# A change to a kernel

A Trainium2 kernel in raw Bass. Each change is traced through the code before it is run; then its result is given, and at the end why.

## The inputs

From the reference program:

~~~python
kernel_name = 'mk_adaln_ffn_d1_seqx_r8_8eb6b4'
_drawn_inputs = setup_inputs
def setup_inputs(seed: int=0):
    np.random.seed(seed)
    _w = jnp.asarray
    def _rec_inputs():
        import jax
        import jax.numpy as jnp
        _rk = jax.random.key(seed)
        x = -0.0003929 + 0.9999 * jax.random.normal(jax.random.fold_in(_rk, 1), (2, 512, 128), jnp.float32)
        _lenS = 512 - jax.random.randint(jax.random.fold_in(_rk, 7), (2,), 0, max(1, 512 // 4) + 1, jnp.int32)
        _lenS2 = 512 - jax.random.randint(jax.random.fold_in(_rk, 8), (2,), 0, max(1, 512 // 4) + 1, jnp.int32)
        cond_1024 = 0.00513981 + 1.0024 * jax.random.normal(jax.random.fold_in(_rk, 11), (2, 128), jnp.float32)
        return (x, cond_1024)
    x, cond_1024 = _rec_inputs()
    def _L0_cond_setup():
        import jax, jax.numpy as jnp
        import numpy as np
        key = jax.random.key(seed)
        k1, k2, k3, k4 = jax.random.split(key, 4)
        B, L, D = (32, 64, 128)
        scale = 1.0 / np.sqrt(D)
        return {'x': jax.random.normal(k1, (B, L, D), dtype=jnp.float32), 'h0': jax.random.normal(k2, (B, D), dtype=jnp.float32), 'Wx': jax.random.normal(k3, (D, D), dtype=jnp.float32) * scale, 'Wh': jax.random.normal(k4, (D, D), dtype=jnp.float32) * scale}
    _L0_cond_all = _L0_cond_setup()
    _L0_cond_in = {k: v for k, v in _L0_cond_all.items() if k in ('Wx', 'Wh')}
    del _L0_cond_all
    def _L0_ffn_setup():
        import jax, jax.numpy as jnp
        import numpy as np
        DIM = 128
        NUM_EXPERTS = 8
        EXPERT_DIM = 384
        B, S = (1, 256)
        key = jax.random.key(seed)
        ks = jax.random.split(key, 7)
        sd = 0.02
        x = jax.random.normal(ks[0], (B, S, DIM), dtype=jnp.float32)
        Wr = jax.random.normal(ks[1], (DIM, NUM_EXPERTS), dtype=jnp.float32) * sd
        br = jnp.zeros((NUM_EXPERTS,), dtype=jnp.float32)
        W1 = jax.random.normal(ks[2], (NUM_EXPERTS, DIM, EXPERT_DIM), dtype=jnp.float32) * sd
        b1 = jnp.zeros((NUM_EXPERTS, EXPERT_DIM), dtype=jnp.float32)
        W2 = jax.random.normal(ks[3], (NUM_EXPERTS, EXPERT_DIM, DIM), dtype=jnp.float32) * sd
        b2 = jnp.zeros((NUM_EXPERTS, DIM), dtype=jnp.float32)
        return {'x': x, 'Wr': Wr, 'br': br, 'W1': W1, 'b1': b1, 'W2': W2, 'b2': b2}
    _L0_ffn_all = _L0_ffn_setup()
    _L0_ffn_in = {k: v for k, v in _L0_ffn_all.items() if k in ('Wr', 'br', 'W1', 'b1', 'W2', 'b2')}
    del _L0_ffn_all
    return {'x': x, 'cond_1024': cond_1024, 'L0_cond_Wx': _L0_cond_in['Wx'], 'L0_cond_Wh': _L0_cond_in['Wh'], 'L0_ffn_Wr': _L0_ffn_in['Wr'], 'L0_ffn_br': _L0_ffn_in['br'], 'L0_ffn_W1': _L0_ffn_in['W1'], 'L0_ffn_b1': _L0_ffn_in['b1'], 'L0_ffn_W2': _L0_ffn_in['W2'], 'L0_ffn_b2': _L0_ffn_in['b2']}
def setup_inputs(seed=0):
    import zlib
    import numpy as np
    out = dict(_drawn_inputs(seed))
    spreads = {'L0_ffn_br': (0.0, 0.1), 'L0_ffn_b1': (0.0, 0.399), 'L0_ffn_b2': (0.0, 0.1)}
    factors = {'cond_1024': 8.0}
    for name, (base, spread) in spreads.items():
        noise = np.random.default_rng([zlib.crc32(name.encode()), seed]).standard_normal(out[name].shape)
        drawn = base * np.exp(spread * noise) if base else spread * noise
        out[name] = jnp.asarray(drawn.astype(out[name].dtype))
    for name, factor in factors.items():
        out[name] = (out[name] * factor).astype(out[name].dtype)
    return out
~~~

## The kernel

This version passes the check below. Lines that stand in the diff are not repeated here, as marked.

~~~python
import concourse.bass as bass
from concourse import mybir
from concourse.alu_op_type import AluOpType as ALU
# ... lines 4 to 17 stand in the diff
        def sb(name, shape, dt=F32):
            return ctx.enter_context(nc.sbuf_tensor(name, shape, dt))
        def ps(name, shape, dt=F32):
            return ctx.enter_context(nc.psum_tensor(name, shape, dt))
        def sem(name):
            return ctx.enter_context(nc.semaphore(name))
        x_sb = sb("x_sb", [N, NCH, D])
        cond_sb = sb("cond_sb", [B, D])
        Wx_sb = sb("Wx_sb", [D, D])
        Wh_sb = sb("Wh_sb", [D, D])
# ... lines 28 to 55 stand in the diff
        cond_loaded = sem("cond_loaded")
        wx_loaded = sem("wx_loaded")
        wh_loaded = sem("wh_loaded")
# ... lines 59 to 270 stand in the diff
def kernel(**inputs):
    import numpy as _np
    import concourse.bacc as _bacc
    from concourse import mybir as _mybir
    from concourse.bass_utils import run_bass_kernel_spmd as _run
    nc = _bacc.Bacc("TRN2", target_bir_lowering=False, num_devices=1)
    arrays, args = {}, []
    for name in _INS:
        a = _np.ascontiguousarray(inputs[name])
        arrays[f"in_{name}_dram"] = a
        args.append(nc.dram_tensor(f"in_{name}_dram", a.shape, _mybir.dt.from_np(a.dtype), kind="ExternalInput").ap())
    for i, (shape, dtype) in enumerate(_OUTS):
        dt = _mybir.dt.from_np(_np.dtype(dtype))
        args.append(nc.dram_tensor(f"out_{i}_dram", shape, dt, kind="ExternalOutput").ap())
    build(nc, *args)
    r = _run(nc, [arrays], core_ids=[0])
    got = tuple(r.results[0][f"out_{i}_dram"] for i in range(len(_OUTS)))
    return got[0]
~~~

## The check

Each version is built for the chip and then run in the instruction-level simulator with its race detector on. The run must end, and the outputs must be finite and agree with the reference within bounds. A version can fail by a data race, a semaphore race, a deadlock, NaN or inf, wrong values, a read of memory that it has not written, or a refusal by the build. The simulator fills memory that was never written with NaN and refuses most reads of bytes that still belong to an earlier tile. The race detector takes semaphore waits and drains, with what follows from them, as order. Queue order serves between TensorE's matmuls and transposes, except in the row-tile case below; on another engine it does not order a compute instruction's write after an earlier compute instruction's read, whatever the distance. It also counts as data races, when nothing orders them, two engines on one PSUM bank and 32-partition quadrant, reads included; two matmuls from different row tiles of one tiling mode into one bank and quadrant; and two Pool instructions in which different Q7 cores both read or both write the same 16 partitions, the cores being counted from each operand's start partition. A wait on an engine's compute instruction covers its earlier compute instructions. Most reads of SBUF or PSUM bytes last written under another tensor's name are refused, padding included.

## Change 1, to the kernel above

~~~diff
--- before.py
+++ after.py
@@ -4,14 +4,29 @@
 from contextlib import ExitStack
 F32 = mybir.dt.float32
 BF16 = mybir.dt.bfloat16
+F16 = mybir.dt.float16
 ACT = mybir.ActivationFunctionType
-AX = mybir.AxisListType
 B, T, D = 2, 512, 128
 E, H = 8, 384
 KB = H // 128
-C = 64
+C = 32
 N = B * C
 NCH = T // C
+UP = 2.0 ** 10
+S_MASK = 2
+S_HM = S_MASK + 2
+S_MM = S_HM + 2
+PER = 2
+MM1 = KB * E + KB
+MM2 = KB * E + 1
+S_GELU = [S_MM + ((k + 1) * (E + 1) - 1) // PER + 1 for k in range(KB)]
+S_TURN, S_STORE = 1, 2
+S_XT, S_XP = 3, 4
+S_XT0, S_XP0 = C - 6, C - 4
+S_W1 = 5
+assert S_W1 + 3 * E + 1 < C
+assert S_MM + (MM1 + MM2 - 1) // PER < C
+assert S_GELU[KB - 1] + 1 < S_MM + (MM1 + (KB - 1) * E) // PER
 def build(nc, x, cond, Wx, Wh, Wr, br, W1, b1, W2, b2, out):
     ctx = ExitStack()
     with ctx:
@@ -28,28 +43,56 @@
         Wr_sb = sb("Wr_sb", [D, E])
         br_sb = sb("br_sb", [N, E])
         W1_sb = sb("W1_sb", [D, E, H])
-        b1_sb = sb("b1_sb", [E, H])
         W2_sb = sb("W2_sb", [128, E, KB, D])
-        b2_sb = sb("b2_sb", [E, D])
+        b_sb = sb("b_sb", [128, H + D])
+        Wh_up = sb("Wh_up", [D, D])
+        Wh_rest = sb("Wh_rest", [D, D])
+        Wh_part = sb("Wh_part", [D, 3, D], BF16)
+        Wh_16 = sb("Wh_16", [D, D], F16)
+        Wr_up = sb("Wr_up", [D, E])
+        Wr_rest = sb("Wr_rest", [D, E])
+        Wr_part = sb("Wr_part", [D, 3, E], BF16)
+        Wr_16 = sb("Wr_16", [D, E], F16)
+        br_up = sb("br_up", [N, E])
+        W1_rest = sb("W1_rest", [D, E, H])
+        W1_part = sb("W1_part", [D, 3, E, H], BF16)
+        W1_16 = sb("W1_16", [D, E, H], F16)
+        W2_rest = sb("W2_rest", [128, E, KB, D])
+        W2_part = sb("W2_part", [128, 3, E, KB, D], BF16)
+        W2_16 = sb("W2_16", [128, E, KB, D], F16)
+        b_rest = sb("b_rest", [128, H + D])
+        b_part = sb("b_part", [128, H + D], BF16)
         ident = sb("ident", [128, 128])
         ident16 = sb("ident16", [128, 128], BF16)
         desc = sb("desc", [N, E])
-        xT = sb("xT", [D, NCH, N])
-        hT = sb("hT", [D, NCH + 1, B, C])
+        x_stage = sb("x_stage", [N, 2, D])
+        xT = sb("xT", [D, 2, N])
+        h0_up = sb("h0_up", [D, B])
+        hi = sb("hi", [D, 2, B, C], F16)
+        lo = sb("lo", [D, 2, B, C], F16)
+        extreme = sb("extreme", [128, 1 + KB])
         logit = sb("logit", [N, E])
-        top = sb("top", [N, 8])
+        top = sb("top", [N, 1])
         cand = sb("cand", [N, E])
         first = sb("first", [N, 1])
-        onehot = sb("onehot", [N, E], BF16)
-        onehotT = sb("onehotT", [E, N])
-        hm = sb("hm", [D, E, N])
+        onehot = sb("onehot", [128, 4, 32], BF16)
+        onehotT = sb("onehotT", [128, N], BF16)
+        mask_up = sb("mask_up", [128, E, N], F16)
+        mask_one = sb("mask_one", [128, E, N], F16)
+        hm_hi = sb("hm_hi", [D, E, N], F16)
+        hm_lo = sb("hm_lo", [D, E, N], F16)
         g = sb("g", [128, KB, N])
-        gm = sb("gm", [128, KB, E, N])
-        y_sb = sb("y_sb", [N, NCH, D])
+        g_hi = sb("g_hi", [128, KB, N], F16)
+        g_lo = sb("g_lo", [128, KB, N], F16)
+        gm_hi = sb("gm_hi", [128, KB, E, N], F16)
+        gm_lo = sb("gm_lo", [128, KB, E, N], F16)
+        yT = sb("yT", [D, N])
+        y_sb = sb("y_sb", [N, 2, D])
         pre = ps("pre", [128, 2, 512])
+        state = ps("state", [128, 256, B])
         mask = ps("mask", [128, E, N])
         z = ps("z", [128, 2, 512])
-        y = ps("y", [128, 512])
+        y = ps("y", [128, 4, 128])
         small = ps("small", [128, 4, 128])
         x0_loaded = sem("x0_loaded")
         x_loaded = sem("x_loaded")
@@ -59,212 +102,418 @@
         wr_loaded = sem("wr_loaded")
         w1_loaded = sem("w1_loaded")
         w2_loaded = sem("w2_loaded")
+        w2_first_loaded = sem("w2_first_loaded")
+        b_loaded = sem("b_loaded")
         ident_zeroed = sem("ident_zeroed")
         ident_ready = sem("ident_ready")
         ident16_ready = sem("ident16_ready")
         desc_ready = sem("desc_ready")
+        pads_zeroed = sem("pads_zeroed")
+        x_staged = sem("x_staged")
         xT_made = sem("xT_made")
         xT_ready = sem("xT_ready")
+        projected = sem("projected")
         h0_made = sem("h0_made")
         h0_ready = sem("h0_ready")
+        wh_up_ready = sem("wh_up_ready")
+        wh_split = sem("wh_split")
+        wh_16_ready = sem("wh_16_ready")
+        wr_split = sem("wr_split")
+        b_split = sem("b_split")
+        w1_cast = sem("w1_cast")
+        w1_rest = sem("w1_rest")
+        w2_split = sem("w2_split")
         summed = sem("summed")
         h_ready = sem("h_ready")
+        lo_ready = sem("lo_ready")
         logits_made = sem("logits_made")
         route_step = sem("route_step")
         onehot_ready = sem("onehot_ready")
         onehotT_made = sem("onehotT_made")
         onehotT_ready = sem("onehotT_ready")
         mask_made = sem("mask_made")
+        mask_up_ready = sem("mask_up_ready")
+        mask_one_ready = sem("mask_one_ready")
         hm_ready = sem("hm_ready")
         z_made = sem("z_made")
         g_ready = sem("g_ready")
+        g_lo_ready = sem("g_lo_ready")
         gm_ready = sem("gm_ready")
         y_made = sem("y_made")
+        yT_ready = sem("yT_ready")
+        y_turned = sem("y_turned")
         y_ready = sem("y_ready")
-        stored = sem("stored")
+        stored = [sem(f"stored_{q}") for q in range(2)]
         block = ctx.enter_context(nc.Block())
-        S_MASK = 5
-        S_MM1 = 9
-        S_MM2 = S_MM1 + KB * (E + 1) + 1
-        R = 5
-        def state(t):
-            k = t + C
-            return hT[:, k // C, :, k % C]
-        def pre_of(t):
-            return pre[:, t // C % 2, t % C:t % C + C + 1:C]
+        def columns(buf, q, s):
+            if buf is pre:
+                return pre[:, q, s:s + C + 1:C]
+            return buf[:, q, :, s]
+        def before(q, s):
+            return (q, s - 1) if s else (1 - q, C - 1)
         @block.sync
         def _(sp):
             for b in range(B):
                 sp.dma_start(x_sb[b * C:(b + 1) * C, 0, :], x[b, 0:C, :]).then_inc(x0_loaded, 16)
-            sp.dma_start(Wh_sb[:, :], Wh).then_inc(wh_loaded, 16)
+            sp.dma_start(W1_sb[:, :, :], W1.rearrange("e d h -> d e h")).then_inc(w1_loaded, 16)
             for b in range(B):
                 sp.dma_start(x_sb[b * C:(b + 1) * C, 1:NCH, :],
                              x[b, C:T, :].rearrange("(c s) d -> s c d", s=C)).then_inc(x_loaded, 16)
-            sp.dma_start(W1_sb[:, :, :], W1.rearrange("e d h -> d e h")).then_inc(w1_loaded, 16)
-            sp.dma_start(b1_sb[:, :], b1).then_inc(w1_loaded, 16)
             sp.dma_start(W2_sb[:, :, :, :].rearrange("p e k d -> p (e k) d"),
                          W2.rearrange("e (k p) d -> p (e k) d", p=128)).then_inc(w2_loaded, 16)
-            sp.dma_start(b2_sb[:, :], b2).then_inc(w2_loaded, 16)
-            for c in range(NCH):
+            def store(c, q):
                 sp.wait_ge(y_ready, c + 1)
                 for b in range(B):
                     sp.dma_start(out[b, c * C:(c + 1) * C, :],
-                                 y_sb[b * C:(b + 1) * C, c, :]).then_inc(stored, 16)
-            sp.wait_ge(stored, 16 * B * NCH)
+                                 y_sb[b * C:(b + 1) * C, q, :]).then_inc(stored[q], 16)
+            for c in range(NCH):
+                store(c, c % 2)
+            for q in range(2):
+                sp.wait_ge(stored[q], 16 * B * (NCH // 2))
         @block.gpsimd
         def _(pool):
+            def stage_x(c, q):
+                if c >= 2:
+                    pool.wait_ge(xT_made, c - 1)
+                nc.gpsimd.tensor_copy(x_stage[:, q, :], x_sb[:, c, :]).then_inc(x_staged, 1)
+            def split_w2(k):
+                w, rest = W2_sb[:, :, k, :], W2_rest[:, :, k, :]
+                nc.gpsimd.tensor_tensor(rest, w, W2_part[:, 0, :, k, :], ALU.subtract).then_inc(w2_split, 1)
+                nc.gpsimd.tensor_copy(W2_16[:, :, k, :], w).then_inc(w2_split, 1)
+                pool.wait_ge(w2_split, 4 * k + 1)
+                nc.gpsimd.tensor_copy(W2_part[:, 1, :, k, :], rest).then_inc(w2_split, 1)
+                pool.wait_ge(w2_split, 4 * k + 3)
+                nc.gpsimd.tensor_tensor(W2_part[:, 2, :, k, :], rest, W2_part[:, 1, :, k, :], ALU.subtract)\
+                  .then_inc(w2_split, 1)
             nc.gpsimd.memset(ident[:, :], 0.0).then_inc(ident_zeroed, 1)
+            nc.gpsimd.memset(b_sb[:, :], 0.0).then_inc(pads_zeroed, 1)
+            nc.gpsimd.memset(onehot[:, :, :], 0.0).then_inc(pads_zeroed, 1)
             pool.wait_ge(ident_zeroed, 1)
             nc.gpsimd.affine_select(out=ident[:, :], in_=ident[:, :], compare_op=ALU.not_equal, fill=1.0,
                                     base=0, pattern=[[-1, 128]], channel_multiplier=1).then_inc(ident_ready, 1)
+            pool.dma_start(Wr_sb[:, :], Wr).then_inc(wr_loaded, 16)
+            pool.dma_start(br_sb[:, :], br.rearrange("(o e) -> o e", o=1).to_broadcast([N, E])).then_inc(wr_loaded, 16)
+            pool.wait_ge(pads_zeroed, 2)
+            for i in range(3):
+                pool.dma_start(b_sb[32 * i:32 * i + E, 0:H], b1).then_inc(b_loaded, 16)
+                pool.dma_start(b_sb[32 * i:32 * i + E, H:H + D], b2).then_inc(b_loaded, 16)
+            pool.dma_start(W2_part[:, 0, :, :, :].rearrange("p e k d -> p (e k) d"),
+                           W2.rearrange("e (k p) d -> p (e k) d", p=128)).then_inc(w2_first_loaded, 16)
             for e in range(E):
                 last = nc.gpsimd.memset(desc[:, e:e + 1], float(E - e))
             last.then_inc(desc_ready, 1)
-        def hidden_gelu(act, c, k):
-            act.wait_ge(z_made, KB * c + k + 1)
-            nc.scalar.activation(g[:, k, :], z[:, k % 2, 0:N], ACT.Gelu).then_inc(g_ready, 1)
+            pool.wait_ge(x_loaded, 16 * B)
+            stage_x(1, 1)
+            pool.wait_ge(w2_loaded, 16)
+            pool.wait_ge(w2_first_loaded, 16)
+            split_w2(0)
+            stage_x(2, 0)
+            split_w2(1)
+            stage_x(3, 1)
+            split_w2(2)
+            for c in range(4, NCH):
+                stage_x(c, c % 2)
         @block.scalar
         def _(act):
+            def step(t, q, s):
+                act.wait_ge(summed, t + 1)
+                nc.scalar.activation(columns(hi, q, s), columns(pre, q, s), ACT.Tanh, scale=1 / UP)
+                nc.scalar.activation(state[:, 0, :], columns(pre, q, s), ACT.Tanh, scale=1 / UP).then_inc(h_ready, 1)
+            def ffn_slot(c, s):
+                if s == 0 and c > 0:
+                    take_y(c - 1)
+                if s == S_MASK + 1:
+                    act.wait_ge(mask_made, c + 1)
+                    nc.scalar.mul(mask_up[:, :, :], mask[:, :, :], UP).then_inc(mask_up_ready, 1)
+                for k in range(KB):
+                    if s == S_GELU[k]:
+                        act.wait_ge(z_made, KB * c + k + 1)
+                        nc.scalar.activation(g_hi[:, k, :], z[:, k % 2, 0:N], ACT.Gelu, scale=1 / UP)
+                        nc.scalar.activation(g[:, k, :], z[:, k % 2, 0:N], ACT.Gelu, scale=1 / UP)\
+                          .then_inc(g_ready, 1)
+            def take_y(c):
+                act.wait_ge(y_made, c + 1)
+                nc.scalar.mul(yT[:, :], y[:, 0, 0:N], 1 / UP).then_inc(yT_ready, 1)
+            def cast_w1(e, i):
+                if i == 0:
+                    nc.scalar.copy(W1_part[:, 0, e, :], W1_sb[:, e, :]).then_inc(w1_cast, 1)
+                elif i == 1:
+                    nc.scalar.copy(W1_16[:, e, :], W1_sb[:, e, :]).then_inc(w1_cast, 1)
+                else:
+                    act.wait_ge(w1_rest, 2 * e + 1)
+                    nc.scalar.copy(W1_part[:, 1, e, :], W1_rest[:, e, :]).then_inc(w1_cast, 1)
             act.dma_start(Wx_sb[:, :], Wx).then_inc(wx_loaded, 16)
+            act.dma_start(Wh_sb[:, :], Wh).then_inc(wh_loaded, 16)
             act.dma_start(cond_sb[:, :], cond).then_inc(cond_loaded, 16)
-            act.dma_start(Wr_sb[:, :], Wr).then_inc(wr_loaded, 16)
-            act.dma_start(br_sb[:, :], br.rearrange("(o e) -> o e", o=1).to_broadcast([N, E])).then_inc(wr_loaded, 16)
-            for t in range(T):
-                c, s = divmod(t, C)
-                act.wait_ge(summed, t + 1)
-                nc.scalar.activation(state(t), pre_of(t), ACT.Tanh).then_inc(h_ready, 1)
-                if c >= 1:
-                    k, r = divmod(s - 2 - S_MM1, E + 1)
-                    if r == E and 0 <= k < KB:
-                        hidden_gelu(act, c - 1, k)
-            for k in range(KB):
-                hidden_gelu(act, NCH - 1, k)
+            act.wait_ge(ident_ready, 1)
+            nc.scalar.activation(yT[:, 0:1], ident[:, 0:1], ACT.Gelu)
+            act.wait_ge(wh_loaded, 16)
+            nc.scalar.copy(Wh_16[:, :], Wh_sb[:, :]).then_inc(wh_16_ready, 1)
+            for c in range(NCH):
+                for s in range(C):
+                    step(c * C + s, c % 2, s)
+                    if c == 0:
+                        e, i = divmod(s - S_W1, 3)
+                        if 0 <= e < E:
+                            if e == 0 and i == 0:
+                                act.wait_ge(w1_loaded, 16)
+                            cast_w1(e, i)
+                    else:
+                        ffn_slot(c - 1, s)
+            for s in range(C):
+                ffn_slot(NCH - 1, s)
+            take_y(NCH - 1)
         @block.vector
         def _(dve):
+            def low_part(out, v, v_hi, by_product):
+                return nc.vector.tensor_tensor_reduce(out=out, in0=v, in1=v_hi, scale=UP, scalar=0.0,
+                                                      op0=ALU.subtract, op1=ALU.max, accum_out=extreme[:, by_product:by_product + 1])
+            def split_state(t, q, s):
+                dve.wait_ge(h_ready, t + 1)
+                low_part(columns(lo, q, s), state[:, 0, :], columns(hi, q, s), 0).then_inc(lo_ready, 1)
+            def ffn_slot(c, q, s):
+                chunk_hi = hi[:, q:q + 1, :, :].rearrange("p o b s -> p o (b s)").to_broadcast([D, E, N])
+                chunk_lo = lo[:, q:q + 1, :, :].rearrange("p o b s -> p o (b s)").to_broadcast([D, E, N])
+                if s == 0:
+                    dve.wait_ge(logits_made, c + 1)
+                    nc.vector.tensor_tensor_reduce(out=logit[:, :], in0=small[0:N, 0, 0:E], in1=br_up[:, :],
+                                                   scale=1.0, scalar=-3.0e38, op0=ALU.add, op1=ALU.max,
+                                                   accum_out=top[:, :]).then_inc(route_step, 1)
+                    dve.wait_ge(route_step, 3 * c + 1)
+                    nc.vector.scalar_tensor_tensor(cand[:, :], logit[:, :], top[:, 0:1], desc[:, :],
+                                                   ALU.is_equal, ALU.mult).then_inc(route_step, 1)
+                    dve.wait_ge(route_step, 3 * c + 2)
+                    nc.vector.tensor_reduce(first[:, :], cand[:, :], mybir.AxisListType.X, ALU.max)\
+                      .then_inc(route_step, 1)
+                elif s == 1:
+                    dve.wait_ge(route_step, 3 * c + 3)
+                    nc.vector.tensor_scalar(onehot[0:N, 0:3, 0:E],
+                                            cand[:, :].rearrange("p (o e) -> p o e", o=1).to_broadcast([N, 3, E]),
+                                            first[:, 0:1], None, ALU.is_equal).then_inc(onehot_ready, 1)
+                if s == S_STORE and c > 0:
+                    add_residual(c - 1, 1 - q)
+                if s == S_HM:
+                    dve.wait_ge(mask_up_ready, c + 1)
+                    nc.vector.tensor_tensor(hm_hi[:, :, :], mask_up[:, :, :], chunk_hi, ALU.mult).then_inc(hm_ready, 1)
+                    nc.vector.tensor_scalar(mask_one[:, :, :], mask_up[:, :, :], 1 / UP, None, ALU.mult)\
+                      .then_inc(mask_one_ready, 1)
+                elif s == S_HM + 1:
+                    dve.wait_ge(mask_one_ready, c + 1)
+                    nc.vector.tensor_tensor(hm_lo[:, :, :], mask_one[:, :, :], chunk_lo, ALU.mult).then_inc(hm_ready, 1)
+                elif s == S_HM + 2:
+                    dve.wait_ge(onehotT_made, c + 1)
+                    nc.vector.tensor_scalar(onehotT[:, :], small[:, 1, 0:N], UP, None, ALU.mult)\
+                      .then_inc(onehotT_ready, 1)
+                for k in range(KB):
+                    if s == S_GELU[k]:
+                        dve.wait_ge(g_ready, KB * c + k + 1)
+                        low_part(g_lo[:, k, :], g[:, k, :], g_hi[:, k, :], 1 + k).then_inc(g_lo_ready, 1)
+                        nc.vector.tensor_tensor(gm_hi[:, k, :, :], mask_up[:, :, :],
+                                                g_hi[:, k:k + 1, :].to_broadcast([128, E, N]), ALU.mult)\
+                          .then_inc(gm_ready, 1)
+                    elif s == S_GELU[k] + 1:
+                        dve.wait_ge(g_lo_ready, KB * c + k + 1)
+                        nc.vector.tensor_tensor(gm_lo[:, k, :, :], mask_one[:, :, :],
+                                                g_lo[:, k:k + 1, :].to_broadcast([128, E, N]), ALU.mult)\
+                          .then_inc(gm_ready, 1)
+            def add_residual(c, q):
+                dve.wait_ge(y_turned, c + 1)
+                if c >= 2:
+                    dve.wait_ge(stored[q], 16 * B * (c // 2))
+                nc.vector.tensor_tensor(y_sb[:, q, :], y[0:N, 1, :], x_sb[:, c, :], ALU.add).then_inc(y_ready, 1)
+            def take_xT(c, q):
+                dve.wait_ge(xT_made, c + 1)
+                nc.vector.tensor_scalar(xT[:, q, :], y[:, 2, 0:N], UP, None, ALU.mult).then_inc(xT_ready, 1)
+            def split_w1(e, i):
+                if i == 1:
+                    dve.wait_ge(w1_cast, 3 * e + 1)
+                    nc.vector.tensor_tensor(W1_rest[:, e, :], W1_sb[:, e, :], W1_part[:, 0, e, :], ALU.subtract)\
+                      .then_inc(w1_rest, 1)
+                elif i == 3:
+                    dve.wait_ge(w1_cast, 3 * e + 3)
+                    nc.vector.tensor_tensor(W1_part[:, 2, e, :], W1_rest[:, e, :], W1_part[:, 1, e, :], ALU.subtract)\
+                      .then_inc(w1_rest, 1)
             dve.wait_ge(ident_ready, 1)
             nc.vector.tensor_copy(ident16[:, :], ident[:, :]).then_inc(ident16_ready, 1)
+            take_xT(0, 0)
+            dve.wait_ge(h0_made, 1)
+            nc.vector.tensor_scalar(h0_up[:, :], y[:, 3, 0:B], UP, None, ALU.mult).then_inc(h0_ready, 1)
+            def split(w, rest, part, done, count):
+                nc.vector.tensor_scalar(part[0], w, UP, None, ALU.mult).then_inc(done, 1)
+                dve.wait_ge(done, count + 1)
+                nc.vector.scalar_tensor_tensor(rest, w, UP, part[0], ALU.mult, ALU.subtract).then_inc(done, 1)
+                dve.wait_ge(done, count + 2)
+                nc.vector.tensor_copy(part[1], rest).then_inc(done, 1)
+                dve.wait_ge(done, count + 3)
+                nc.vector.tensor_tensor(part[2], rest, part[1], ALU.subtract).then_inc(done, 1)
+            dve.wait_ge(pads_zeroed, 2)
+            dve.wait_ge(desc_ready, 1)
+            dve.wait_ge(wh_loaded, 16)
+            split(Wh_sb[:, :], Wh_rest[:, :], [Wh_part[:, i, :] for i in range(3)], wh_split, 0)
+            def first_chunk_slot(s):
+                if s == 1:
+                    dve.wait_ge(wr_loaded, 32)
+                    nc.vector.tensor_scalar(Wr_part[:, 0, :], Wr_sb[:, :], UP, None, ALU.mult).then_inc(wr_split, 1)
+                    nc.vector.tensor_scalar(br_up[:, :], br_sb[:, :], UP, None, ALU.mult).then_inc(wr_split, 1)
+                    nc.vector.tensor_copy(Wr_16[:, :], Wr_sb[:, :]).then_inc(wr_split, 1)
+                elif s == 2:
+                    dve.wait_ge(wr_split, 1)
+                    nc.vector.scalar_tensor_tensor(Wr_rest[:, :], Wr_sb[:, :], UP, Wr_part[:, 0, :],
+                                                   ALU.mult, ALU.subtract).then_inc(wr_split, 1)
+                    dve.wait_ge(wr_split, 4)
+                    nc.vector.tensor_copy(Wr_part[:, 1, :], Wr_rest[:, :]).then_inc(wr_split, 1)
+                elif s == 5:
+                    dve.wait_ge(wr_split, 5)
+                    nc.vector.tensor_tensor(Wr_part[:, 2, :], Wr_rest[:, :], Wr_part[:, 1, :], ALU.subtract)\
+                      .then_inc(wr_split, 1)
+                elif s == 7:
+                    dve.wait_ge(b_loaded, 16 * 6)
+                    nc.vector.tensor_copy(b_part[:, :], b_sb[:, :]).then_inc(b_split, 1)
+                elif s == 10:
+                    dve.wait_ge(b_split, 1)
+                    nc.vector.tensor_tensor(b_rest[:, 0:H], b_sb[:, 0:H], b_part[:, 0:H], ALU.subtract)\
+                      .then_inc(b_split, 1)
+                elif s == 13:
+                    nc.vector.tensor_tensor(b_rest[:, H:H + D], b_sb[:, H:H + D], b_part[:, H:H + D],
+                                            ALU.subtract).then_inc(b_split, 1)
+                elif s in (16, 19):
+                    i = 1 if s == 16 else 2
+                    dve.wait_ge(b_split, 3)
+                    nc.vector.tensor_copy(b_part[32 * i:32 * i + 32, :], b_rest[32 * i:32 * i + 32, :])\
+                      .then_inc(b_split, 1)
+                elif s == 22:
+                    dve.wait_ge(b_split, 5)
+                    nc.vector.tensor_tensor(b_part[64:96, :], b_rest[64:96, :], b_part[64:96, :], ALU.subtract)\
+                      .then_inc(b_split, 1)
             for c in range(NCH):
-                dve.wait_ge(xT_made, c + 1)
-                nc.vector.tensor_copy(xT[:, c, :], y[:, 0:N]).then_inc(xT_ready, 1)
-                if c == 0:
-                    dve.wait_ge(h0_made, 1)
-                    nc.vector.tensor_copy(state(-1), small[:, 2, 0:B]).then_inc(h0_ready, 1)
-            dve.wait_ge(wr_loaded, 32)
-            dve.wait_ge(desc_ready, 1)
-            for c in range(NCH):
-                dve.wait_ge(logits_made, c + 1)
-                nc.vector.tensor_tensor(logit[:, :], small[:, 0, 0:E], br_sb[:, :], ALU.add).then_inc(route_step, 1)
-                dve.wait_ge(route_step, 4 * c + 1)
-                nc.vector.max(top[:, :], logit[:, :]).then_inc(route_step, 1)
-                dve.wait_ge(route_step, 4 * c + 2)
-                nc.vector.scalar_tensor_tensor(cand[:, :], logit[:, :], top[:, 0:1], desc[:, :],
-                                               ALU.is_equal, ALU.mult).then_inc(route_step, 1)
-                dve.wait_ge(route_step, 4 * c + 3)
-                nc.vector.tensor_reduce(first[:, :], cand[:, :], AX.X, ALU.max).then_inc(route_step, 1)
-                dve.wait_ge(route_step, 4 * c + 4)
-                nc.vector.tensor_scalar(onehot[:, :], cand[:, :], first[:, 0:1], None,
-                                        ALU.is_equal).then_inc(onehot_ready, 1)
-                dve.wait_ge(onehotT_made, c + 1)
-                nc.vector.tensor_copy(onehotT[:, :], small[0:E, 1, :]).then_inc(onehotT_ready, 1)
-                dve.wait_ge(mask_made, c + 1)
-                nc.vector.tensor_tensor(hm[:, :, :], mask[:, :, :],
-                                        hT[:, c + 1:c + 2, :, :].rearrange("p o b s -> p o (b s)")
-                                        .to_broadcast([D, E, N]), ALU.mult).then_inc(hm_ready, 1)
-                for k in range(KB):
-                    dve.wait_ge(g_ready, KB * c + k + 1)
-                    nc.vector.tensor_tensor(gm[:, k, :, :], mask[:, :, :],
-                                            g[:, k:k + 1, :].to_broadcast([128, E, N]), ALU.mult).then_inc(gm_ready, 1)
-                dve.wait_ge(y_made, c + 1)
-                nc.vector.tensor_tensor(y_sb[:, c, :], y[:, 0:D], x_sb[:, c, :], ALU.add).then_inc(y_ready, 1)
+                for s in range(C):
+                    split_state(c * C + s, c % 2, s)
+                    if c == 0:
+                        for e in range(E):
+                            split_w1(e, s - S_W1 - 3 * e)
+                        first_chunk_slot(s)
+                    else:
+                        ffn_slot(c - 1, 1 - c % 2, s)
+                    if s == (S_XT if c else S_XT0) and c + 1 < NCH:
+                        take_xT(c + 1, 1 - c % 2)
+            for s in range(C):
+                ffn_slot(NCH - 1, 1, s)
+            add_residual(NCH - 1, 1)
         @block.tensor
         def _(pe):
-            def transpose_x(c):
-                if c >= 1:
-                    pe.wait_ge(xT_ready, c)
-                nc.tensor.transpose(y[:, 0:N], x_sb[:, c, :], ident[:, :]).then_inc(xT_made, 1)
-            def project_x(c):
+            def transpose_x(c, q):
+                if c == 0:
+                    nc.tensor.transpose(y[:, 2, 0:N], x_sb[:, 0, :], ident[0:N, 0:N]).then_inc(xT_made, 1)
+                else:
+                    pe.wait_ge(x_staged, c)
+                    nc.tensor.transpose(y[:, 2, 0:N], x_stage[:, q, :], ident[0:N, 0:N]).then_inc(xT_made, 1)
+            def project_x(c, q):
                 pe.wait_ge(xT_ready, c + 1)
-                nc.tensor.matmul(pre[:, c % 2, 0:N], Wx_sb[:, :], xT[:, c, :], start=True, stop=True)
-            def step(t):
-                c, s = divmod(t, C)
-                if t:
-                    pe.wait_ge(h_ready, t)
-                nc.tensor.matmul(pre_of(t), Wh_sb[:, :], state(t - 1), start=False, stop=True,
-                                 skip_group_check=True).then_inc(summed, 1)
-            def ffn_slot(c, s):
-                if s == 0:
-                    if c == 0:
-                        pe.wait_ge(wr_loaded, 32)
-                    pe.wait_ge(h_ready, C * (c + 1))
-                    nc.tensor.matmul(small[0:N, 0, 0:E], hT[:, c + 1, :, :].rearrange("p b s -> p (b s)"),
-                                     Wr_sb[:, :], start=True, stop=True).then_inc(logits_made, 1)
-                elif s == S_MASK:
-                    pe.wait_ge(onehot_ready, c + 1)
-                    nc.tensor.matmul(small[0:E, 1, :], onehot[:, :], ident16[:, :], start=True, stop=True)\
-                      .then_inc(onehotT_made, 1)
-                    for e in range(E // 2):
-                        nc.tensor.matmul(mask[:, e, :], onehot[:, e:e + 1].to_broadcast([N, 128]), ident16[:, :],
-                                         start=True, stop=True)
-                elif s == S_MASK + 1:
-                    for e in range(E // 2, E):
-                        last = nc.tensor.matmul(mask[:, e, :], onehot[:, e:e + 1].to_broadcast([N, 128]),
-                                                ident16[:, :], start=True, stop=True)
-                    last.then_inc(mask_made, 1)
-                elif S_MM1 <= s < S_MM1 + KB * (E + 1):
-                    k, e = divmod(s - S_MM1, E + 1)
-                    if c == 0 and k == 0 and e == 0:
-                        pe.wait_ge(w1_loaded, 32)
+                nc.tensor.matmul(pre[:, q, 0:N], Wx_sb[:, :], xT[:, q, :], start=True, stop=True)
+            def add(out, parts, v_hi, w_16, v_lo, start, stop):
+                for i in (0, 1, 2):
+                    nc.tensor.matmul(out, parts[i], v_hi, start=start and i == 0, stop=False)
+                return nc.tensor.matmul(out, w_16, v_lo, start=False, stop=stop)
+            def step(t, q, s):
+                def add_state(part, state_part):
+                    return nc.tensor.matmul(columns(pre, q, s), part, state_part, start=False, stop=True,
+                                            skip_group_check=True)
+                pe.wait_ge(h_ready, t)
+                for i in (2, 1, 0):
+                    add_state(Wh_part[:, i, :], columns(hi, *before(q, s)))
+                pe.wait_ge(lo_ready, t)
+                add_state(Wh_16[:, :], columns(lo, *before(q, s))).then_inc(summed, 1)
+            def product(c, n):
+                if n < MM1:
+                    k, e = divmod(n, E + 1)
+                    if e == 0 and k == 0:
+                        pe.wait_ge(hm_ready, 2 * (c + 1))
+                    elif e == 0 and k >= 2:
+                        pe.wait_ge(g_ready, KB * c + k - 1)
                     if e < E:
-                        if k == 0 and e == 0:
-                            pe.wait_ge(hm_ready, c + 1)
-                        elif k >= 2 and e == 0:
-                            pe.wait_ge(g_ready, KB * c + k - 1)
-                        nc.tensor.matmul(z[:, k % 2, 0:N], W1_sb[:, e, k * 128:(k + 1) * 128], hm[:, e, :],
-                                         start=(e == 0), stop=False)
+                        cols = slice(k * 128, (k + 1) * 128)
+                        add(z[:, k % 2, 0:N], [W1_part[:, i, e, cols] for i in range(3)], hm_hi[:, e, :],
+                            W1_16[:, e, cols], hm_lo[:, e, :], start=(e == 0), stop=False)
                     else:
                         if k == 0:
                             pe.wait_ge(onehotT_ready, c + 1)
-                        nc.tensor.matmul(z[:, k % 2, 0:N], b1_sb[:, k * 128:(k + 1) * 128], onehotT[:, :],
+                        nc.tensor.matmul(z[:, k % 2, 0:N], b_part[:, k * 128:(k + 1) * 128], onehotT[:, :],
                                          start=False, stop=True).then_inc(z_made, 1)
-                elif S_MM2 <= s < S_MM2 + 1 + KB * E:
-                    k, e = divmod(s - S_MM2, E)
-                    if c == 0 and k == 0 and e == 0:
-                        pe.wait_ge(w2_loaded, 32)
+                elif n < MM1 + MM2:
+                    k, e = divmod(n - MM1, E)
                     if k < KB:
                         if e == 0:
-                            pe.wait_ge(gm_ready, KB * c + k + 1)
-                        nc.tensor.matmul(y[:, 0:D], gm[:, k, e, :], W2_sb[:, e, k, :],
-                                         start=(k == 0 and e == 0), stop=False)
+                            pe.wait_ge(gm_ready, 2 * (KB * c + k + 1))
+                        add(y[:, 0, 0:N], [W2_part[:, i, e, k, :] for i in range(3)], gm_hi[:, k, e, :],
+                            W2_16[:, e, k, :], gm_lo[:, k, e, :], start=(k == 0 and e == 0), stop=False)
                     else:
-                        nc.tensor.matmul(y[:, 0:D], onehotT[:, :], b2_sb[:, :], start=False, stop=True)\
+                        nc.tensor.matmul(y[:, 0, 0:N], b_part[:, H:H + D], onehotT[:, :], start=False, stop=True)\
                           .then_inc(y_made, 1)
+            def turn_y(c):
+                pe.wait_ge(yT_ready, c + 1)
+                nc.tensor.transpose(y[0:N, 1, :], yT[:, :], ident[:, :]).then_inc(y_turned, 1)
+            def ffn_slot(c, q, s):
+                if s == 0:
+                    chunk_hi = hi[:, q, :, :].rearrange("p b s -> p (b s)")
+                    chunk_lo = lo[:, q, :, :].rearrange("p b s -> p (b s)")
+                    for i in range(3):
+                        nc.tensor.matmul(small[0:N, 0, 0:E], chunk_hi, Wr_part[:, i, :], start=(i == 0), stop=False)
+                    nc.tensor.matmul(small[0:N, 0, 0:E], chunk_lo, Wr_16[:, :], start=False, stop=True)\
+                      .then_inc(logits_made, 1)
+                if s == S_TURN and c > 0:
+                    turn_y(c - 1)
+                if s == S_MASK:
+                    pe.wait_ge(onehot_ready, c + 1)
+                    for e in range(E):
+                        last = nc.tensor.matmul(mask[:, e, :], onehot[:, 0, e:e + 1].to_broadcast([128, 128]),
+                                                ident16[:, 0:N], start=True, stop=True)
+                    last.then_inc(mask_made, 1)
+                elif s == S_MASK + 1:
+                    nc.tensor.matmul(small[:, 1, 0:N], onehot[:, :, :].rearrange("p i e -> p (i e)"),
+                                     ident16[:, 0:N], start=True, stop=True).then_inc(onehotT_made, 1)
+                elif s >= S_MM:
+                    for n in range(PER * (s - S_MM), PER * (s - S_MM + 1)):
+                        if c == 0 and n == 0:
+                            pe.wait_ge(w1_cast, 3 * E)
+                            pe.wait_ge(w1_rest, 2 * E)
+                            pe.wait_ge(b_split, 6)
+                        if c == 0 and n >= MM1 and (n - MM1) % E == 0 and (n - MM1) // E < KB:
+                            pe.wait_ge(w2_split, 4 * ((n - MM1) // E + 1))
+                        product(c, n)
             pe.wait_ge(ident_ready, 1)
             pe.wait_ge(x0_loaded, 16 * B)
-            transpose_x(0)
+            transpose_x(0, 0)
             pe.wait_ge(cond_loaded, 16)
-            nc.tensor.transpose(small[:, 2, 0:B], cond_sb[:, :], ident[0:B, 0:B]).then_inc(h0_made, 1)
+            pe.wait_ge(xT_ready, 1)
+            nc.tensor.transpose(y[:, 3, 0:B], cond_sb[:, :], ident[0:B, 0:B]).then_inc(h0_made, 1)
             pe.wait_ge(wx_loaded, 16)
-            project_x(0)
+            project_x(0, 0)
             pe.wait_ge(wh_loaded, 16)
             pe.wait_ge(h0_ready, 1)
+            nc.tensor.matmul(columns(pre, 0, 0), Wh_sb[:, :], h0_up[:, :], start=False, stop=True,
+                             skip_group_check=True).then_inc(summed, 1)
+            pe.wait_ge(wh_split, 4)
+            pe.wait_ge(wh_16_ready, 1)
             for c in range(NCH):
                 for s in range(C):
-                    step(c * C + s)
-                    if c == 0:
-                        j, r = divmod(s - 12, 6)
-                        if 0 <= j < NCH - 1:
-                            if r == 0:
-                                if j == 0:
-                                    pe.wait_ge(x_loaded, 16 * B)
-                                transpose_x(j + 1)
-                        if s == C - 1:
-                            pe.wait_ge(ident16_ready, 1)
-                    else:
-                        ffn_slot(c - 1, s)
-                    if s == C - 2 and c + 1 < NCH:
-                        project_x(c + 1)
+                    if c + s:
+                        step(c * C + s, c % 2, s)
+                    if c == 1 and s == 0:
+                        pe.wait_ge(wr_split, 6)
+                        pe.wait_ge(ident16_ready, 1)
+                    if c >= 1:
+                        ffn_slot(c - 1, 1 - c % 2, s)
+                    if c + 1 < NCH:
+                        if s == (S_XT if c else S_XT0):
+                            if c >= 2:
+                                pe.wait_ge(y_ready, c - 1)
+                            transpose_x(c + 1, 1 - c % 2)
+                        elif s == (S_XP if c else S_XP0):
+                            project_x(c + 1, 1 - c % 2)
+            pe.wait_ge(lo_ready, T)
             for s in range(C):
-                ffn_slot(NCH - 1, s)
+                ffn_slot(NCH - 1, 1, s)
+            turn_y(NCH - 1)
 _INS = ["x", "cond_1024", "L0_cond_Wx", "L0_cond_Wh", "L0_ffn_Wr", "L0_ffn_br", "L0_ffn_W1", "L0_ffn_b1",
         "L0_ffn_W2", "L0_ffn_b2"]
 _OUTS = [((B, T, D), "float32")]
~~~

### Trace

1. Hunks in order.
- Constants: `C = 32`, so N = 64, NCH = 16; S_MASK 2, S_HM 4, S_MM 6, MM1 27, MM2 25, S_GELU = [11, 15, 20], S_XT0 26, S_XP0 28.
- Buffers: split weights in bf16/fp16, two-slot `hi`, `lo`, `xT`, `x_stage`, `y_sb`; new PSUM tensor `state`; `y` becomes [128, 4, 128].
- Semaphores: many new ones, `stored` per slot.
- SP: loads reordered, stores from two slots. Pool: memsets, bias and casting DMAs, `stage_x`, `split_w2`.
- ACT: two Tanh per step, `mask_up`, Gelu, `take_y`, `cast_w1`. DVE: `low_part`, routing, splits, `add_residual`, `take_xT`. PE: four matmuls per product, `turn_y`.

2. Asserts: 5+24+1 = 30 < 32; 6+51//2 = 31 < 32; 21 < 6+43//2 = 27. All hold.

3. PSUM: `pre` 2 banks, `state` 512 fp32 = 1, `mask` 8×64 fp32 = 1, `z` 2, `y` 1, `small` 1; 8 of 8. SBUF bytes per partition, large items: `x_sb` 8192; W1 12288+12288+18432+6144 = 49152; W2 also 49152; `gm_hi`, `gm_lo` 6144 together; the rest under 30 KiB. Under 140 KiB of ≈208.

4. Operands. Pool touches only SBUF; the casting DMA into `W2_part[:, 0]` is issued by `pool`, the SWDGE path. `low_part` has one PSUM input, `state`. `b_rest[64:96]` and `b_part[64:96]` start in one quadrant. PSUM writes by ACT are fp32. Matmuls pair bf16 weights with fp16 `v_hi`; the Trainium skill does not say whether the builder accepts mixed 2-byte dtypes. The fp16 `out` with fp32 `accum_out` is a similar open build point.

5. `state`, one slot. ACT step t writes `state[:, 0, :]` after `summed >= t + 1`. DVE read t−1 increments `lo_ready` to t; PE runs `pe.wait_ge(lo_ready, t)` before the matmul that raises `summed` to t+1. Ordered. `extreme[:, 0]` is rewritten each step under the same chain through `h_ready`.

6. `hi`/`lo` slot reuse. Chunk c is read by DVE at slots 4, 5 of chunk c+1 and rewritten in chunk c+2. Later `lo_ready` increments cover those reads, through `summed` and `h_ready`. Logits at s = 0: `step` has waited `h_ready >= t` and `lo_ready >= t` with t = 32(c+1), the whole previous chunk. The tail has `pe.wait_ge(lo_ready, T)`.

7. Bank `y`, prologue. PE transposes x0, DVE `take_xT(0, 0)` reads, `pe.wait_ge(xT_ready, 1)` precedes the cond transpose. DVE reads `y[:, 3]`, `h0_ready` orders PE. Chunk 0: transpose at s = 26, DVE reads at its slot 26, PE waits `xT_ready >= 2` at s = 28. No overlap.

8. Bank `y`, steady state, chunk c = 2. The last product n = 51 at s = 31 of chunk 1 raises `y_made` to 1. ACT at s = 0 runs `take_y(0)`; PE at s = 1 waits `yT_ready >= 1`, writes `y[0:N, 1]`; DVE at s = 2 `add_residual(0, 0)`; PE at s = 3 waits `y_ready >= c − 1 = 1`, transposes; DVE reads; PE s = 4 waits `xT_ready`. MM2 starts at n = 27, s = 19 with `start` set, ends at s = 31; no transpose falls inside, so the written bits survive. `yT` rewrite by ACT follows `y_made`, a later matmul. Slot check: `add_residual(c - 1, 1 - q)` with ffn index 1, q = 1 gives chunk 0, slot 0, matching `store(0, 0)`.

9. Tail. ACT `ffn_slot(15, 0)` takes y 14, PE turns 14 at s = 1, DVE adds at s = 2. PE MM2 then writes bank `y` at s = 19. Is the DVE read finished? PE waits `hm_ready >= 32`, incremented by DVE at slots 4, 5, later than the add. Covered. `stored[q]` for c = 14: 32×7 = 224, the seven even stores 0 to 12. The next store on that slot needs `y_ready >= 15`, so no other increment can meet the wait.

10. Bank `small`. Logits written at PE s = 0, read by DVE slot 0. PE writes `small[:, 1]` at s = 3 after `onehot_ready` (DVE slot 1). DVE reads at slot 6. Next logits follow `lo_ready`. Tail onehotT read at slot 6 has no later PE write. Bank `mask` is read by ACT only, at slot 3; the next write is a chunk later.

11. Tail, same-engine hazards without steps between slots. `mask_up` rewritten by ACT after `mask_made >= 16`; earlier DVE readers ran in chunk 15, covered by `lo_ready >= T`. `onehot` rewrite: PE reads of the prior round precede `logits_made`. `cand`, `logit`: DVE waited `logits_made`, which follows `lo_ready`. `gm_lo` waits `g_lo_ready`; `mask_one` was waited at slot 5. `hm_hi` rewrite follows PE reads through `mask_made` then `mask_up_ready`. `gm_hi` rewrite follows `z_made`. `z` bank 0 for k = 2 (n = 18) waits `g_ready >= 3c + 1`; k = 0 of the next chunk follows `gm_ready >= 2(3c+3)` waited at n = 43. `g_hi[k]` precedes `g[k]` on ACT, covered by `g_ready`.

12. `pre`. `project_x(c+1)` at s = 4 writes bank 1−c%2; its last ACT read, step 32c−1, was waited through `h_ready`. `start=True` clears the written bits of the whole bank and sets those of columns 0:64; steps accumulate on `s:s + 33:32`, columns s and s+32. The projection has no increment but precedes `summed` in TensorE order.

13. Pool. `memset b_sb`, `onehot`, then `pads_zeroed >= 2` before the DMAs. `stage_x(c)` waits `xT_made >= c − 1`, the count after transpose c−2, the earlier reader of that slot; c = 2 overwrites nothing read. Consecutive `split_w2` instructions: the first reads `w` and the second reads `w`, all from partition 0, the same cores on the same partitions. `x_stage` spans partitions 0:64 on both operands. Does Pool block? `stage_x(3)` needs `xT_made >= 2` (chunk 0, s = 26), then `split_w2(2)`, needed by PE at chunk 1, s = 27; `x_staged >= 2` is needed at chunk 1, s = 3, after `split_w2(0)`. No cycle. Counts: 4k+1, 4k+3, total 4(k+1), increments from one engine.

14. W1 split. ACT slots 5+3e, 6+3e, 7+3e; the third waits `w1_rest >= 2e + 1`. DVE slot 6+3e does i = 1 (count 2e+1), slot 8+3e does i = 3 (2e+2), with expert e−1's i = 3 at slot 5+3e before it. e = 7 ends at slot 29. The `w1_cast` wait of DVE slot 6+3e is on ACT slot 5+3e only. DVE's read of `W1_sb` follows `w1_cast`, after ACT's `w1_loaded` wait. Totals 24 and 16 match PE.

15. Bias split. Slot 13 reads `b_part[:, H:]` after the slot-10 wait. Slots 16, 19 overwrite `b_part` rows after `b_split >= 3`; slot 22 waits 5. Rows 64:96 become rest − bf16(rest), the third part; rows 96:128 are zero. `br_up` is read after `wr_split >= 4`. `Wr_rest` written at slot 2, read after waits 4, 5.

16. Values. State: parts sum to UP·Wh against `hi`, plus Wh_16·(UP·(v−hi)), plus Wx·(UP·x); Tanh scale 1/UP. First step: `Wh_sb`·`h0_up` in fp32, so large cond never enters fp16. FFN: unscaled W1 parts × `hm_hi` (1024·hi, at most 1024) plus W1_16 × `hm_lo`; bias × UP `onehotT` at rows 0:8, 32:40, 64:72. `gm_hi` = 1024·g overflows fp16 only for g ≥ 64; z has spread near 0.45. `onehot` rows 64:128 are zero, so `ident16[:, 0:N]` gives the mask. The dummy Gelu into `yT[:, 0:1]` is ordered by later `h_ready` chains.

17. Weighing. No certain fault surfaced; open points are the mixed-dtype matmuls and the recurrence's precision over 512 steps, which the split keeps near fp32. The riskiest new access is the shared bank `y`, closed by `pe.wait_ge(y_ready, c - 1)` and `pe.wait_ge(yT_ready, c + 1)`. The forecast is a pass, with a build refusal or routing mismatch as residual risk.

Verdict before the run: it passes the check (chance of passing: 66 in 100).

### Result

The version passed the check.

## Why change 1 passed

A near version failed with a semaphore race:

~~~text
SemaphoreRace: DVE (I-2415) waits for semaphore $149 stored >= 32, which can be met by SP (I-59) (incremented it to 16), SP (I-60) (incremented it to 32) and also by SP (I-62) (incremented it to 48), SP (I-63) (incremented it to 64): on hardware the wait may pass after either.
~~~

From that version to this one:

~~~diff
--- before.py
+++ after.py
@@ -144,5 +144,5 @@
         y_turned = sem("y_turned")
         y_ready = sem("y_ready")
-        stored = sem("stored")
+        stored = [sem(f"stored_{q}") for q in range(2)]
         block = ctx.enter_context(nc.Block())
         def columns(buf, q, s):
@@ -166,8 +166,9 @@
                 for b in range(B):
                     sp.dma_start(out[b, c * C:(c + 1) * C, :],
-                                 y_sb[b * C:(b + 1) * C, q, :]).then_inc(stored, 16)
+                                 y_sb[b * C:(b + 1) * C, q, :]).then_inc(stored[q], 16)
             for c in range(NCH):
                 store(c, c % 2)
-            sp.wait_ge(stored, 16 * B * NCH)
+            for q in range(2):
+                sp.wait_ge(stored[q], 16 * B * (NCH // 2))
         @block.gpsimd
         def _(pool):
@@ -319,5 +320,5 @@
                 dve.wait_ge(y_turned, c + 1)
                 if c >= 2:
-                    dve.wait_ge(stored, 16 * B * (c - 1))
+                    dve.wait_ge(stored[q], 16 * B * (c // 2))
                 nc.vector.tensor_tensor(y_sb[:, q, :], y[0:N, 1, :], x_sb[:, c, :], ALU.add).then_inc(y_ready, 1)
             def take_xT(c, q):
~~~

The change shrinks `y_sb` to two slots, so DVE's `add_residual` now overwrites a slot that SP's earlier stores read. The kernel it replaces had a slot per chunk and waited on `stored` only at its end.

The guard is `dve.wait_ge(stored[q], 16 * B * (c // 2))`, with one semaphore per slot. At c = 2 it needs `stored[0] >= 32`. Only chunk 0's two stores have been issued on that semaphore. The next pair on it waits `y_ready >= 3`, which this very add raises.

The near version waited `stored >= 16 * B * (c - 1)` on one semaphore, also 32 at c = 2. Chunk 1's stores need only `y_ready >= 2`, so they can be in flight too. The message names two pairs that can meet the wait: I-59 and I-60, likely chunk 0, and I-62 and I-63, likely chunk 1.

The rule comes from the message and from the Trainium skill, "DMA: Bandwidth & Descriptors". Completion is not first-in-first-out per issuing engine, so a later DMA's increments can fill the count. A shared semaphore does not show that a slot's own stores are done when another slot's uncounted increments are ordered neither after the wait nor after the increments that the wait counts. On a chip the add could then overwrite slot 0 before chunk 0 has been stored (not run).

The trace in hindsight. Step 9 decided it: `stored[q]` at c = 14 needs 32×7 = 224, and the next store there waits `y_ready >= 15`. Step 17 ranked bank `y` riskiest instead.

Step 16's "z has spread near 0.45" is an estimate from the input spreads, which the result shown does not measure.

The result settles three open doubts for the build and simulator only: the bf16×fp16 matmuls, the fp16 `out` with an fp32 `accum_out` in `low_part`, and precision over 512 steps.

To carry over. When a DMA-stored output buffer shrinks to rotating slots, check that every increment which the wait before overwriting a slot does not count is ordered after that wait or after the increments that it counts. If another slot's uncounted stores can be in flight with neither order, a shared counting semaphore does not guarantee that the slot's own stores are done.
